# A change to a kernel

A Trainium2 kernel in raw Bass. Each change is traced through the code before it is run; then its result is given, and at the end why.

## The inputs

The reference program's inputs, by name, type and shape:

~~~text
dense_ctx: float32 [512, 16]
ids: int32 [512, 32]
tbl_0: float32 [1250, 32]
tbl_1: float32 [12500, 32]
tbl_2: float32 [125000, 32]
tbl_3: float32 [12500, 32]
tbl_4: float32 [125000, 32]
tbl_5: float32 [12500, 32]
tbl_6: float32 [12500, 32]
tbl_7: float32 [1000, 32]
tbl_8: float32 [1000, 32]
tbl_9: float32 [12500, 32]
tbl_10: float32 [1000, 32]
tbl_11: float32 [125000, 32]
tbl_12: float32 [125000, 32]
tbl_13: float32 [12500, 32]
tbl_14: float32 [125000, 32]
tbl_15: float32 [125000, 32]
tbl_16: float32 [1000, 32]
tbl_17: float32 [1000, 32]
tbl_18: float32 [12500, 32]
tbl_19: float32 [1000, 32]
tbl_20: float32 [125000, 32]
tbl_21: float32 [1250, 32]
tbl_22: float32 [1000, 32]
tbl_23: float32 [1000, 32]
tbl_24: float32 [1250, 32]
tbl_25: float32 [1250, 32]
tbl_26: float32 [1250, 32]
tbl_27: float32 [1250, 32]
tbl_28: float32 [1000, 32]
tbl_29: float32 [1250, 32]
tbl_30: float32 [1250, 32]
tbl_31: float32 [1000, 32]
W_top1: float32 [272, 512]
b_top1: float32 [512]
W_top2: float32 [512, 256]
b_top2: float32 [256]
W_top3: float32 [256, 1]
L0_rec_filter_0: float32 [1, 1024, 128]
L0_rec_filter_1: float32 [1, 4096, 128]
~~~

## The kernel

This version passes the check below.

~~~python
from contextlib import ExitStack
import numpy as np
import concourse.bass as bass
from concourse import mybir
BATCH, FIELDS, DIM, MAPS = 512, 32, 32, 128
DENSE, HID1, HID2 = 16, 512, 256
P = 128
TILES = BATCH // P
D_GROUP = 4
GROUPS_TILE = DIM // D_GROUP
GROUPS = TILES * GROUPS_TILE
CHUNKS = GROUPS * D_GROUP
SHIFTS = FIELDS // 2
TAIL = FIELDS // 2
KQ = SHIFTS * FIELDS // P
BANK = 512
H_BANK = BANK // MAPS
HQ = FIELDS // H_BANK
TAIL_ROWS = 4 * TAIL
ACT_BANKS = (0, 2, 4, 6)
DVE_BANKS = tuple(hq for hq in range(HQ) if hq not in ACT_BANKS)
ACT_C, DVE_C = len(ACT_BANKS), len(DVE_BANKS)
ACT_N, DVE_N = D_GROUP * ACT_C, D_GROUP * DVE_C
ACT_RING, DVE_RING, PROD_RING = 2, 4, 2 * ACT_C
STT_N = DVE_N * H_BANK
SUM_N = 2 * D_GROUP
assert ACT_C == 4 and ACT_N % ACT_RING == 0 and DVE_N % DVE_RING == 0 and ACT_N % PROD_RING == 0
TURN_AT = (2, 7)
EVACUATE_AT = (3, 0)
PAIRS_AT = {(0, 3): 0, (0, 5): 1, (0, 7): 2, (1, 3): 3}
LOADS = 2 * (P // FIELDS)
L1_AT = {(1, 1): 0, (1, 5): 1, (2, 1): 2, (2, 5): 3, (2, 7): 4}
HIGH_AT, LOW_AT = (3, 0), (3, 1)
BLOCKS = 4
F_BLOCK = FIELDS // BLOCKS
GATHER_CHUNKS = 22
EARLY = slice(0, TILES - 1)
LATE = slice(TILES - 1, TILES)
def mlp_part(tiles):
    return 0 if tiles == EARLY else 1
def cin_tower(nc, dense, ids, tables, w_top1, b_top1, w_top2, b_top2, w_top3, w0_a, w0_b, w1, out):
    f32, f32r, i32 = mybir.dt.float32, mybir.dt.float32r, mybir.dt.int32
    ALU, ACT = mybir.AluOpType, mybir.ActivationFunctionType
    with ExitStack() as ctx:
        def sb(name, shape, dt=f32):
            return ctx.enter_context(nc.sbuf_tensor("sb_" + name, shape, dt))
        def sem(name):
            return ctx.enter_context(nc.semaphore(name))
        ids_sb = sb("ids", [P, TILES, FIELDS], i32)
        ids_next = sb("ids_next", [P, FIELDS], i32)
        rows_next = sb("rows_next", [P, FIELDS, DIM])
        emb = sb("emb", [P, DIM, FIELDS])
        xs = sb("xs", [P, 2, D_GROUP, FIELDS])
        tail_raw = sb("tail_raw", [P, D_GROUP, TAIL])
        tails = sb("tails", [P, 2, D_GROUP * TAIL_ROWS], f32r)
        tails_t = sb("tails_t", [P, 2 * P], f32r)
        x_rows = sb("x_rows", [P, 2, P])
        x_t = sb("x_t", [P, P])
        x_own = sb("x_own", [P, D_GROUP * P])
        pairs = sb("pairs", [P, KQ, D_GROUP * P])
        w0m = sb("w0m", [P, KQ, MAPS])
        w0m_b = sb("w0m_b", [P, KQ, MAPS])
        w0t = sb("w0t", [P, MAPS])
        w0t_b = sb("w0t_b", [P, MAPS])
        w0t_hi = sb("w0t_hi", [P, MAPS], f32r)
        w0t_r = sb("w0t_r", [P, 2, MAPS], f32r)
        ident = sb("ident", [P, P])
        ident_r = sb("ident_r", [P, P], f32r)
        c1_hi = sb("c1_hi", [P, 2, D_GROUP * P], f32r)
        c1_lo = sb("c1_lo", [P, 2, D_GROUP * P], f32r)
        w1_raw = sb("w1_raw", [P, FIELDS, MAPS])
        w1_hi = sb("w1_hi", [P, FIELDS * MAPS], f32r)
        w1_lo = sb("w1_lo", [P, FIELDS * MAPS], f32r)
        prod = sb("prod", [P, PROD_RING, BANK])
        gpair = sb("gpair", [P, 2 * BANK])
        gsum = sb("gsum", [P, D_GROUP, BANK])
        gfold = sb("gfold", [P, D_GROUP, BANK // 2])
        acc = sb("acc", [P, 2, D_GROUP, 2 * MAPS])
        c2 = sb("c2", [P, D_GROUP, MAPS])
        s1 = sb("s1", [P, TILES, D_GROUP * P])
        s2 = sb("s2", [P, TILES, D_GROUP * MAPS])
        wt1 = sb("wt1", [P, 2, HID1])
        wt1_d = sb("wt1_d", [DENSE, HID1])
        wt2 = sb("wt2", [P, HID1 // P, HID2])
        wt3 = sb("wt3", [P, HID2 // P])
        bt1 = sb("bt1", [P, HID1 // P])
        bt2 = sb("bt2", [P, HID2 // P])
        dense_sb = sb("dense", [P, TILES, DENSE])
        dense_t = sb("dense_t", [DENSE, BATCH])
        f1 = sb("f1", [P, BATCH])
        f2b = sb("f2b", [P, TILES, MAPS])
        f2 = sb("f2", [P, BATCH])
        s_half = sb("s_half", [P, 2, TILES, 2 * P])
        h1 = sb("h1", [P, HID1 // P, BATCH])
        h2 = sb("h2", [P, HID2 // P, BATCH])
        y_sb = sb("y", [1, BATCH])
        banks = [ctx.enter_context(nc.psum_tensor(f"bank{i}", [P, BANK], f32)) for i in range(8)]
        ps_turn, ps_c1 = banks[0], banks[1]
        ps_act, ps_dve = banks[2:2 + ACT_RING], banks[2 + ACT_RING:]
        ids_in, w0_in, w1_in, mlp_in = map(sem, ("ids_in", "w0_in", "w1_in", "mlp_in"))
        sums_zeroed = sem("sums_zeroed")
        ids_staged, emb_first, emb_ready, settled = map(sem, ("ids_staged", "emb_first", "emb_ready", "settled"))
        gathered = [sem(f"gathered_{i}") for i in range(BLOCKS)]
        ident_steps, ident_ready, w0_steps, w1_hi_ready, w1_lo_ready = map(sem, ("ident_steps", "ident_ready", "w0_steps", "w1_hi_ready", "w1_lo_ready"))
        xs_ready, row_steps, pairs_ready, tail_used = map(sem, ("xs_ready", "row_steps", "pairs_ready", "tail_used"))
        turned, evacuated, l1_done = map(sem, ("turned", "evacuated", "l1_done"))
        written, spread, sp_settled = map(sem, ("written", "spread", "sp_settled"))
        hi_ready, lo_ready, c1_free = map(sem, ("hi_ready", "lo_ready", "c1_free"))
        act_full, dve_full, products, stt_done = map(sem, ("act_full", "dve_full", "products", "stt_done"))
        sums, folded, final_steps = map(sem, ("sums", "folded", "final_steps"))
        mlp_fold, mlp_turned, mlp_copied = map(sem, ("mlp_fold", "mlp_turned", "mlp_copied"))
        h1_full, h1_ready, h2_full, h2_ready = map(sem, ("h1_full", "h1_ready", "h2_full", "h2_ready"))
        y_full, y_ready, stored = map(sem, ("y_full", "y_ready", "stored"))
        ROW_STEPS = 4
        W0_DMAS, MLP_DMAS = 4, 7
        turned_x = nc.dram_tensor("turned_x", (2, 2 * FIELDS, D_GROUP * P), f32).ap()
        block = ctx.enter_context(nc.Block())
        @block.sync
        def _(sp):
            sp.dma_start(ids_sb[:, :, :], ids.rearrange("(t p) f -> p t f", p=P)).then_inc(ids_in, 16)
            sp.dma_start(w1_raw[:, :, :], w1.rearrange("(h m) n -> m h n", m=MAPS)).then_inc(w1_in, 16)
            sp.dma_start(wt1[:, :, :], w_top1[0:2 * P, :].rearrange("(k p) n -> p k n", p=P)).then_inc(mlp_in, 16)
            sp.dma_start(wt1_d[:, :], w_top1[2 * P:2 * P + DENSE, :]).then_inc(mlp_in, 16)
            sp.dma_start(wt2[:, :, :], w_top2.rearrange("(k p) n -> p k n", p=P)).then_inc(mlp_in, 16)
            sp.dma_start(wt3[:, :], w_top3.rearrange("(k p) o -> p (k o)", p=P),
                         allow_slow_non_contiguous=True).then_inc(mlp_in, 16)
            sp.dma_start(bt1[:, :], b_top1.rearrange("(k p) -> p k", p=P),
                         allow_slow_non_contiguous=True).then_inc(mlp_in, 16)
            sp.dma_start(bt2[:, :], b_top2.rearrange("(k p) -> p k", p=P),
                         allow_slow_non_contiguous=True).then_inc(mlp_in, 16)
            sp.dma_start(dense_sb[:, :, :], dense.rearrange("(t p) f -> p t f", p=P)).then_inc(mlp_in, 16)
            def spread_rows(n, parity):
                slot, row = turned_x[parity], D_GROUP * P
                if not isinstance(n, int) or n >= 2:
                    sp.wait_ge(spread, 16 * LOADS * (n - 1))
                    sp.sem_inc(sp_settled, 1)
                sp.wait_ge(evacuated, 2 * n + 1)
                sp.sem_inc(sp_settled, 1)
                for half in range(2):
                    dst = bass.AP(slot.tensor, slot.offset + half * FIELDS * row, [[P, D_GROUP], [row, FIELDS], [1, P]])
                    sp.dma_start(dst, x_t[:, :]).then_inc(written, 16)
                sp.wait_ge(written, 32 * (n + 1))
                sp.sem_inc(sp_settled, 1)
                if not isinstance(n, int) or n >= 1:
                    sp.wait_ge(pairs_ready, KQ * n)
                    sp.sem_inc(sp_settled, 1)
                for a in range(P // FIELDS):
                    sp.dma_start(x_own[a * FIELDS:(a + 1) * FIELDS, :], slot[0:FIELDS, :]).then_inc(spread, 16)
                if not isinstance(n, int) or n >= 1:
                    sp.wait_ge(l1_done, n)
                    sp.sem_inc(sp_settled, 1)
                for a in range(P // FIELDS):
                    src = bass.AP(slot.tensor, slot.offset + a * row, [[row, FIELDS], [P // FIELDS * row, KQ], [1, row]])
                    sp.dma_start(pairs[a * FIELDS:(a + 1) * FIELDS, :, :], src).then_inc(spread, 16)
            spread_rows(0, 0)
            spread_rows(1, 1)
            with sp.Fori(1, GROUPS // 2) as i:
                spread_rows(2 * i, 0)
                spread_rows(2 * i + 1, 1)
            sp.wait_ge(y_ready, 2)
            sp.dma_start(out.rearrange("b o -> o b"), y_sb[:, :]).then_inc(stored, 16)
            sp.wait_ge(stored, 16)
        @block.gpsimd
        def _(pool):
            def wait(semaphore, value):
                if not isinstance(value, int) or value > 0:
                    pool.wait_ge(semaphore, value)
            def settle():
                pool.sem_inc(settled, 1)
            def gather(src_ids, f):
                nc.gpsimd.indirect_dma_start(
                    out=rows_next[:, f, :], out_offset=None, in_=tables[f],
                    in_offset=bass.IndirectOffsetOnAxis(ap=src_ids, axis=0)).then_inc(gathered[f // F_BLOCK], 16)
            def switch_tile(t):
                for block_sem in gathered:
                    pool.wait_ge(block_sem, 16 * F_BLOCK * (t + 1))
                pool.wait_ge(xs_ready, GROUPS_TILE * t)
                pool.wait_ge(row_steps, ROW_STEPS * GROUPS_TILE * t)
                settle()
                nc.gpsimd.tensor_copy(emb[:, :, :], rows_next[:, :, :].rearrange("p f d -> p d f")).then_inc(emb_ready, 1)
                pool.wait_ge(emb_ready, t)
                settle()
            def stage_rows(n, parity, d0):
                x = emb[:, d0:d0 + D_GROUP, :]
                twice = lambda ap: ap.unsqueeze(2).to_broadcast([P, D_GROUP, 2, TAIL])
                x_a, x_b = twice(x[:, :, 0:TAIL]), twice(x[:, :, TAIL:2 * TAIL])
                slots = tails[:, parity, :].rearrange("p (d a s h) -> p d a s h", d=D_GROUP, a=2, s=2)
                wait(row_steps, ROW_STEPS * n)
                settle()
                nc.gpsimd.tensor_copy(x_rows[:, parity, :].rearrange("p (d f) -> p d f", d=D_GROUP), x).then_inc(row_steps, 1)
                nc.gpsimd.tensor_tensor(out=tail_raw[:, :, :], in0=x[:, :, 0:TAIL], in1=x[:, :, TAIL:2 * TAIL],
                                        op=ALU.mult).then_inc(row_steps, 1)
                nc.gpsimd.tensor_tensor(out=slots[:, :, :, 0, :], in0=x_a, in1=x_b, op=ALU.mult).then_inc(row_steps, 1)
                pool.wait_ge(row_steps, ROW_STEPS * n + 3)
                nc.gpsimd.tensor_tensor(out=slots[:, :, :, 1, :], in0=twice(tail_raw[:, :, :]),
                                        in1=slots[:, :, :, 0, :].bitcast(f32), op=ALU.subtract).then_inc(row_steps, 1)
            def stage_scalars(d0, parity):
                nc.gpsimd.tensor_copy(xs[:, parity, :, :], emb[:, d0:d0 + D_GROUP, 0:FIELDS]).then_inc(xs_ready, 1)
            def add_products(g, c):
                wait(sums, SUM_N * g + 2 * c)
                if c == 0:
                    wait(folded, g)
                pool.wait_ge(products, ACT_N * g + ACT_C * (c + 1))
                both = prod[:, (c % 2) * ACT_C:(c % 2 + 1) * ACT_C, :].rearrange("p k n -> p (k n)")
                nc.gpsimd.tensor_tensor(out=gpair[:, :], in0=both[:, 0:2 * BANK], in1=both[:, 2 * BANK:4 * BANK],
                                        op=ALU.add).then_inc(sums, 1)
                pool.wait_ge(sums, SUM_N * g + 2 * c + 1)
                nc.gpsimd.tensor_tensor(out=gsum[:, c, :], in0=gpair[:, 0:BANK], in1=gpair[:, BANK:2 * BANK],
                                        op=ALU.add).then_inc(sums, 1)
            def fold(g):
                pool.wait_ge(sums, SUM_N * (g + 1))
                wait(final_steps, 3 * g)
                nc.gpsimd.tensor_tensor(out=gfold[:, :, :], in0=gsum[:, :, 0:BANK // 2], in1=gsum[:, :, BANK // 2:BANK],
                                        op=ALU.add).then_inc(folded, 1)
            nc.gpsimd.memset(ident[:, :], 0.0).then_inc(ident_steps, 1)
            pool.wait_ge(ident_steps, 1)
            nc.gpsimd.affine_select(out=ident[:, :], in_=ident[:, :], compare_op=ALU.not_equal, fill=1.0, base=0,
                                    pattern=[[-1, P]], channel_multiplier=1).then_inc(ident_steps, 1)
            pool.wait_ge(ids_in, 16)
            for f in range(FIELDS):
                gather(ids_sb[:, 0, f:f + 1], f)
            pool.wait_ge(emb_first, BLOCKS)
            stage_rows(0, 0, 0)
            stage_scalars(0, 0)
            stage_rows(1, 1, D_GROUP)
            def batch_tile(t, last):
                for j in range(GROUPS_TILE):
                    g = GROUPS_TILE * t + j
                    for c in range(D_GROUP):
                        q = D_GROUP * j + c
                        if not last:
                            if q == 0:
                                nc.gpsimd.tensor_copy(ids_next[:, :], ids_sb[:, t + 1, :]).then_inc(ids_staged, 1)
                                pool.wait_ge(ids_staged, t + 1)
                                settle()
                            if q < GATHER_CHUNKS:
                                for f in range(q * FIELDS // GATHER_CHUNKS, (q + 1) * FIELDS // GATHER_CHUNKS):
                                    gather(ids_next[:, f:f + 1], f)
                        if c == 1 and not (last and j == GROUPS_TILE - 1):
                            wait(products, ACT_N * g)
                            wait(stt_done, STT_N * g)
                            settle()
                            stage_scalars(D_GROUP * ((j + 1) % GROUPS_TILE), (j + 1) % 2)
                        if c == 1 and not (last and j >= GROUPS_TILE - 2):
                            if j == GROUPS_TILE - 2:
                                switch_tile(t + 1)
                            pool.wait_ge(turned, g + 1)
                            stage_rows(g + 2, j % 2, D_GROUP * ((j + 2) % GROUPS_TILE))
                        add_products(g, c)
                    fold(g)
            batch_tile(0, False)
            with pool.Fori(1, TILES - 1) as t:
                batch_tile(t, False)
            batch_tile(TILES - 1, True)
        @block.tensor
        def _(pe):
            def turn(n, parity):
                pe.wait_ge(row_steps, ROW_STEPS * (n + 1))
                if not isinstance(n, int) or n >= 1:
                    pe.wait_ge(evacuated, 2 * n)
                nc.tensor.transpose(ps_turn[:, 0:P], x_rows[:, parity, :], ident[:, :])
                for j in range(2):
                    last = nc.tensor.transpose(ps_turn[:, (j + 1) * P:(j + 2) * P].bitcast(f32r),
                                               tails[:, parity, j * P:(j + 1) * P], ident_r[:, :])
                last.then_inc(turned, 1)
            def layer1(n, step):
                if step == 0:
                    pe.wait_ge(evacuated, 2 * n + 2)
                    if not isinstance(n, int) or n >= 1:
                        pe.wait_ge(c1_free, n)
                    by_parity = ps_c1[:, :].rearrange("p (j s b) -> p s j b", s=2, b=P)
                    for s in range(2):
                        last = nc.tensor.matmul(by_parity[:, s], w0t_r[:, s, :], tails_t[:, :], start=s == 0, stop=False)
                    last.then_inc(tail_used, 1)
                else:
                    kq = step - 1
                    pe.wait_ge(pairs_ready, KQ * n + step)
                    last = nc.tensor.matmul(ps_c1[:, :], w0m[:, kq, :], pairs[:, kq, :], start=False, stop=step == KQ)
                    if step == KQ:
                        last.then_inc(l1_done, 1)
            def group(g, parity, first=False, before_last=False, last=False):
                pe.wait_ge(hi_ready, g + 1)
                pe.wait_ge(lo_ready, g + 1)
                for c in range(D_GROUP):
                    hi, lo = (x[:, parity, c * P:(c + 1) * P] for x in (c1_hi, c1_lo))
                    for hq in range(HQ):
                        if last and (c, hq) == (3, 0):
                            turn_features(EARLY)
                        if (c, hq) == TURN_AT and not (last or before_last):
                            turn(g + 2, parity)
                        if not last:
                            if (c, hq) in L1_AT:
                                layer1(g + 1, L1_AT[c, hq])
                        if hq in ACT_BANKS:
                            k = ACT_C * c + ACT_BANKS.index(hq)
                            if not (first and k < ACT_RING):
                                pe.wait_ge(products, ACT_N * g + k + 1 - ACT_RING)
                            bank, full = ps_act[k % ACT_RING], act_full
                        else:
                            k = DVE_C * c + DVE_BANKS.index(hq)
                            if not (first and k < DVE_RING):
                                pe.wait_ge(stt_done, STT_N * g + H_BANK * (k + 1 - DVE_RING))
                            bank, full = ps_dve[k % DVE_RING], dve_full
                        cols = slice(hq * BANK, (hq + 1) * BANK)
                        nc.tensor.matmul(bank[:, :], hi, w1_hi[:, cols], start=True, stop=False)
                        nc.tensor.matmul(bank[:, :], hi, w1_lo[:, cols], start=False, stop=False)
                        nc.tensor.matmul(bank[:, :], lo, w1_hi[:, cols], start=False, stop=True).then_inc(full, 1)
            def turn_features(tiles):
                part = mlp_part(tiles)
                if part == 0:
                    pe.wait_ge(mlp_in, 16 * MLP_DMAS)
                else:
                    pe.wait_ge(h2_ready, HID2 // P)
                for i, t in enumerate(range(tiles.start, tiles.stop)):
                    last = nc.tensor.transpose(ps_turn[0:DENSE, i * P:(i + 1) * P], dense_sb[:, t, :], ident[:, :])
                last.then_inc(mlp_turned, 1)
                pe.wait_ge(mlp_fold, 4 * (part + 1))
                for i, t in enumerate(range(tiles.start, tiles.stop)):
                    last = nc.tensor.transpose(ps_c1[:, i * P:(i + 1) * P], f2b[:, t, :], ident[:, :])
                last.then_inc(mlp_turned, 1)
            def mlp(tiles):
                part, cols = mlp_part(tiles), slice(tiles.start * P, tiles.stop * P)
                n = cols.stop - cols.start
                pe.wait_ge(mlp_copied, 2 * (part + 1))
                for m in range(HID1 // P):
                    if m == 2:
                        pe.wait_ge(products, ACT_N * GROUPS)
                    if m == 2 and part:
                        pe.wait_ge(y_ready, part)
                    maps, bank = slice(m * P, (m + 1) * P), banks[m]
                    nc.tensor.matmul(bank[:, 0:n], wt1[:, 0, maps], f1[:, cols], start=True, stop=False)
                    nc.tensor.matmul(bank[:, 0:n], wt1[:, 1, maps], f2[:, cols], start=False, stop=False)
                    nc.tensor.matmul(bank[:, 0:n], wt1_d[:, maps], dense_t[:, cols], start=False, stop=True).then_inc(h1_full, 1)
                for m in range(HID2 // P):
                    for k in range(HID1 // P):
                        if m == 0:
                            pe.wait_ge(h1_ready, HID1 // P * part + max(k, 1) + 1)
                        last = nc.tensor.matmul(banks[m][:, 0:n], wt2[:, k, m * P:(m + 1) * P], h1[:, k, cols],
                                                start=k == 0, stop=k == HID1 // P - 1)
                    last.then_inc(h2_full, 1)
                for k in range(HID2 // P):
                    pe.wait_ge(h2_ready, HID2 // P * part + k + 1)
                    last = nc.tensor.matmul(banks[2][0:1, 0:n], wt3[:, k:k + 1], h2[:, k, cols], start=k == 0, stop=k == HID2 // P - 1)
                last.then_inc(y_full, 1)
            pe.wait_ge(ident_steps, 2)
            pe.wait_ge(ident_ready, 1)
            turn(0, 0)
            turn(1, 1)
            pe.wait_ge(w0_steps, 7)
            for step in range(KQ + 1):
                layer1(0, step)
            pe.wait_ge(w1_hi_ready, 1)
            pe.wait_ge(w1_lo_ready, 1)
            group(0, 0, first=True)
            with pe.Fori(0, (GROUPS - 2) // 2 - 1) as i:
                group(2 * i + 1, 1)
                group(2 * i + 2, 0)
            group(GROUPS - 3, 1)
            group(GROUPS - 2, 0, before_last=True)
            group(GROUPS - 1, 1, last=True)
            mlp(EARLY)
            turn_features(LATE)
            mlp(LATE)
        @block.scalar
        def _(act):
            for src, dst in (w0_a, w0m), (w0_b, w0m_b):
                act.dma_start(dst[:, :, :], src[0:KQ * P, :].rearrange("(k p) n -> p k n", p=P)).then_inc(w0_in, 16)
            for src, dst in (w0_a, w0t), (w0_b, w0t_b):
                repeated = bass.AP(src.tensor, src.offset + KQ * P * MAPS, [[0, P // TAIL], [MAPS, TAIL], [1, MAPS]])
                act.dma_start(dst[:, :], repeated).then_inc(w0_in, 16)
            act.wait_ge(w1_in, 16)
            nc.scalar.activation(w1_hi[:, :], w1_raw[:, :, :].rearrange("p h n -> p (h n)"), ACT.Copy).then_inc(w1_hi_ready, 1)
            def evacuate(n):
                later = not isinstance(n, int) or n >= 1
                act.wait_ge(turned, n + 1)
                if later:
                    act.wait_ge(written, 32 * n)
                nc.scalar.activation(x_t[:, :], ps_turn[:, 0:P], ACT.Copy).then_inc(evacuated, 1)
                if later:
                    act.wait_ge(tail_used, n)
                nc.scalar.activation(tails_t[:, :], ps_turn[:, P:3 * P], ACT.Copy).then_inc(evacuated, 1)
            def high_part(n, parity):
                act.wait_ge(l1_done, n + 1)
                nc.scalar.activation(c1_hi[:, parity, :], ps_c1[:, :], ACT.Relu).then_inc(hi_ready, 1)
            def group(g, parity, first=False, before_last=False, last=False):
                act.wait_ge(xs_ready, g + 1)
                for c in range(D_GROUP):
                    for hq in range(HQ):
                        if (c, hq) == EVACUATE_AT and not (last or before_last):
                            evacuate(g + 2)
                        if not last:
                            if (c, hq) == HIGH_AT:
                                high_part(g + 1, 1 - parity)
                        if hq not in ACT_BANKS:
                            continue
                        i = ACT_BANKS.index(hq)
                        k = ACT_C * c + i
                        if i == 0 and (c >= 2 or not first):
                            act.wait_ge(sums, SUM_N * g + 2 * (c - 2) + 1)
                        act.wait_ge(act_full, ACT_N * g + k + 1)
                        for j in range(H_BANK):
                            h = hq * H_BANK + j
                            cols = slice(j * MAPS, (j + 1) * MAPS)
                            last_product = nc.scalar.activation(prod[:, k % PROD_RING, cols], ps_act[k % ACT_RING][:, cols],
                                                                ACT.Copy, scale=xs[:, parity, c, h:h + 1])
                        last_product.then_inc(products, 1)
            def copy_features(tiles):
                part, cols = mlp_part(tiles), slice(tiles.start * P, tiles.stop * P)
                n = cols.stop - cols.start
                act.wait_ge(mlp_turned, 2 * part + 1)
                nc.scalar.activation(dense_t[:, cols], ps_turn[0:DENSE, 0:n], ACT.Copy).then_inc(mlp_copied, 1)
                act.wait_ge(mlp_turned, 2 * part + 2)
                nc.scalar.activation(f2[:, cols], ps_c1[:, 0:n], ACT.Copy).then_inc(mlp_copied, 1)
            evacuate(0)
            high_part(0, 0)
            evacuate(1)
            group(0, 0, first=True)
            with act.Fori(0, (GROUPS - 2) // 2 - 1) as i:
                group(2 * i + 1, 1)
                group(2 * i + 2, 0)
            group(GROUPS - 3, 1)
            group(GROUPS - 2, 0, before_last=True)
            group(GROUPS - 1, 1, last=True)
            copy_features(EARLY)
            for tiles in (EARLY, LATE):
                part, cols = mlp_part(tiles), slice(tiles.start * P, tiles.stop * P)
                n = cols.stop - cols.start
                if part:
                    copy_features(tiles)
                for m in range(HID1 // P):
                    act.wait_ge(h1_full, HID1 // P * part + m + 1)
                    nc.scalar.activation(h1[:, m, cols], banks[m][:, 0:n], ACT.Relu, bias=bt1[:, m:m + 1]).then_inc(h1_ready, 1)
                for m in range(HID2 // P):
                    act.wait_ge(h2_full, HID2 // P * part + m + 1)
                    nc.scalar.activation(h2[:, m, cols], banks[m][:, 0:n], ACT.Relu, bias=bt2[:, m:m + 1]).then_inc(h2_ready, 1)
                act.wait_ge(y_full, part + 1)
                nc.scalar.activation(y_sb[:, cols], banks[2][0:1, 0:n], ACT.Copy).then_inc(y_ready, 1)
        @block.vector
        def _(dve):
            nc.vector.memset(s1[:, :, :], 0.0).then_inc(sums_zeroed, 1)
            nc.vector.memset(s2[:, :, :], 0.0).then_inc(sums_zeroed, 1)
            dve.wait_ge(ident_steps, 2)
            nc.vector.tensor_copy(ident_r[:, :], ident[:, :]).then_inc(ident_ready, 1)
            dve.wait_ge(w0_in, 16 * W0_DMAS)
            nc.vector.memset(w0m_b[0:FIELDS, 0, :], 0.0).then_inc(w0_steps, 1)
            nc.vector.tensor_tensor(out=w0t[:, :], in0=w0t[:, :], in1=w0t_b[:, :], op=ALU.add).then_inc(w0_steps, 1)
            dve.wait_ge(w0_steps, 2)
            nc.vector.tensor_tensor(out=w0m[:, :, :], in0=w0m[:, :, :], in1=w0m_b[:, :, :], op=ALU.add)
            nc.vector.tensor_copy(w0t_hi[:, :], w0t[:, :])
            dve.wait_ge(sums_zeroed, 1)
            nc.vector.tensor_copy(w0t_r[:, :, :].rearrange("p s m -> p (s m)"), s1[:, 0, 0:2 * MAPS]).then_inc(w0_steps, 1)
            dve.wait_ge(w0_steps, 3)
            for s in range(2):
                rows = slice(s * TAIL_ROWS, (s + 1) * TAIL_ROWS)
                nc.vector.tensor_copy(w0t_r[rows, s, :], w0t[rows, :]).then_inc(w0_steps, 1)
            dve.wait_ge(w0_steps, 5)
            for s in range(2):
                rows = slice(s * TAIL_ROWS + TAIL_ROWS // 2, (s + 1) * TAIL_ROWS)
                nc.vector.tensor_tensor(out=w0t_r[rows, s, :], in0=w0t[rows, :], in1=w0t_hi[rows, :].bitcast(f32),
                                        op=ALU.subtract).then_inc(w0_steps, 1)
            dve.wait_ge(w1_hi_ready, 1)
            nc.vector.tensor_tensor(out=w1_lo[:, :], in0=w1_raw[:, :, :].rearrange("p h n -> p (h n)"),
                                    in1=w1_hi[:, :].bitcast(f32), op=ALU.subtract).then_inc(w1_lo_ready, 1)
            for i in range(BLOCKS):
                fields = slice(i * F_BLOCK, (i + 1) * F_BLOCK)
                dve.wait_ge(gathered[i], 16 * F_BLOCK)
                nc.vector.tensor_copy(emb[:, :, fields], rows_next[:, fields, :].rearrange("p f d -> p d f")).then_inc(emb_first, 1)
            def make_pairs(n, kq):
                if kq == 0:
                    dve.wait_ge(spread, 16 * LOADS * (n + 1))
                nc.vector.tensor_tensor(out=pairs[:, kq, :], in0=pairs[:, kq, :], in1=x_own[:, :],
                                        op=ALU.mult).then_inc(pairs_ready, 1)
            def low_part(n, parity, tile):
                dve.wait_ge(hi_ready, n + 1)
                nc.vector.scalar_tensor_tensor(out=c1_lo[:, parity, :], in0=ps_c1[:, :], scalar=0.0,
                                               in1=c1_hi[:, parity, :].bitcast(f32), op0=ALU.max,
                                               op1=ALU.subtract).then_inc(lo_ready, 1)
                dve.wait_ge(c1_free, n)
                nc.vector.scalar_tensor_tensor(out=s1[:, tile, :], in0=ps_c1[:, :], scalar=0.0, in1=s1[:, tile, :],
                                               op0=ALU.max, op1=ALU.add).then_inc(c1_free, 1)
            def finish(n, parity, tile, step):
                if step == 0:
                    dve.wait_ge(folded, n + 1)
                    nc.vector.tensor_tensor(out=acc[:, parity, :, :], in0=acc[:, parity, :, :], in1=gfold[:, :, :],
                                            op=ALU.add).then_inc(final_steps, 1)
                elif step == 1:
                    dve.wait_ge(final_steps, 3 * n + 1)
                    nc.vector.tensor_tensor(out=c2[:, :, :], in0=acc[:, parity, :, 0:MAPS],
                                            in1=acc[:, parity, :, MAPS:2 * MAPS], op=ALU.add).then_inc(final_steps, 1)
                else:
                    dve.wait_ge(final_steps, 3 * n + 2)
                    nc.vector.scalar_tensor_tensor(out=s2[:, tile, :], in0=c2[:, :, :].rearrange("p d n -> p (d n)"),
                                                   scalar=0.0, in1=s2[:, tile, :], op0=ALU.max,
                                                   op1=ALU.add).then_inc(final_steps, 1)
            def group(g, parity, tile_next, tile_before, first=False, last=False):
                dve.wait_ge(xs_ready, g + 1)
                for c in range(D_GROUP):
                    if c == D_GROUP - 1 and not first:
                        dve.wait_ge(final_steps, 3 * g)
                    i = 0
                    for hq in range(HQ):
                        if (c, hq) in PAIRS_AT and not last:
                            make_pairs(g + 1, PAIRS_AT[c, hq])
                        if (c, hq) == LOW_AT and not last:
                            low_part(g + 1, 1 - parity, tile_next)
                        if last and (c, hq) == (2, 0):
                            fold_features(EARLY)
                        if hq in ACT_BANKS:
                            continue
                        k = DVE_C * c + DVE_BANKS.index(hq)
                        if c == 1 and not first and k > DVE_C:
                            finish(g - 1, 1 - parity, tile_before, k - DVE_C - 1)
                        dve.wait_ge(dve_full, DVE_N * g + k + 1)
                        bank = ps_dve[k % DVE_RING]
                        for j in range(H_BANK):
                            h = hq * H_BANK + j
                            half = acc[:, parity, c, (i % 2) * MAPS:(i % 2 + 1) * MAPS]
                            source = bank[:, j * MAPS:(j + 1) * MAPS]
                            x_h = xs[:, parity, c, h:h + 1]
                            if i < 2:
                                ins = nc.vector.tensor_scalar(half, source, x_h, None, ALU.mult)
                            else:
                                dve.wait_ge(stt_done, STT_N * g + H_BANK * k + j - 1)
                                ins = nc.vector.scalar_tensor_tensor(out=half, in0=source, scalar=x_h, in1=half,
                                                                     op0=ALU.mult, op1=ALU.add)
                            ins.then_inc(stt_done, 1)
                            i += 1
            def fold_features(tiles):
                part = mlp_part(tiles)
                f1_t = f1[:, :].rearrange("p (t b) -> p t b", t=TILES)
                for m, (src, dst) in enumerate(((s2, f2b[:, tiles, :]), (s1, f1_t[:, tiles, :]))):
                    nc.vector.tensor_tensor(out=s_half[:, m, tiles, :], in0=src[:, tiles, 0:2 * P],
                                            in1=src[:, tiles, 2 * P:4 * P], op=ALU.add).then_inc(mlp_fold, 1)
                    dve.wait_ge(mlp_fold, 4 * part + 2 * m + 1)
                    nc.vector.tensor_tensor(out=dst, in0=s_half[:, m, tiles, 0:P], in1=s_half[:, m, tiles, P:2 * P],
                                            op=ALU.add).then_inc(mlp_fold, 1)
            dve.wait_ge(sums_zeroed, 2)
            for kq in range(KQ):
                make_pairs(0, kq)
            low_part(0, 0, 0)
            group(0, 0, 0, 0, first=True)
            with dve.Fori(0, (GROUPS - 2) // 2) as i:
                group(2 * i + 1, 1, (i + 1) // 4, i // 4)
                group(2 * i + 2, 0, (2 * i + 3) // 8, (2 * i + 1) // 8)
            group(GROUPS - 1, 1, None, TILES - 1, last=True)
            dve.wait_ge(stt_done, STT_N * GROUPS)
            for step in range(3):
                finish(GROUPS - 1, 1, TILES - 1, step)
            dve.wait_ge(final_steps, 3 * GROUPS)
            fold_features(LATE)
def kernel(**inputs):
    import concourse.bacc as bacc
    from concourse.bass_utils import run_bass_kernel_spmd
    nc = bacc.Bacc("TRN2", target_bir_lowering=False, num_devices=1)
    h, k = np.arange(FIELDS)[None, :], np.arange(SHIFTS + 1)[:, None]
    other = (h + k) % FIELDS
    rows_a = (h * FIELDS + other).reshape(-1)[:SHIFTS * FIELDS + TAIL]
    rows_b = (other * FIELDS + h).reshape(-1)[:SHIFTS * FIELDS + TAIL]
    filter_0 = np.asarray(inputs["L0_rec_filter_0"])[0]
    arrays = {"dense_ctx": inputs["dense_ctx"], "ids": inputs["ids"]}
    arrays |= {f"tbl_{f}": inputs[f"tbl_{f}"] for f in range(FIELDS)}
    arrays |= {name: inputs[name] for name in ("W_top1", "b_top1", "W_top2", "b_top2", "W_top3")}
    arrays |= {"w0_a": filter_0[rows_a], "w0_b": filter_0[rows_b],
               "w1": np.asarray(inputs["L0_rec_filter_1"])[0]}
    arrays = {name: np.ascontiguousarray(a) for name, a in arrays.items()}
    ap = {name: nc.dram_tensor(name, a.shape, mybir.dt.from_np(a.dtype), kind="ExternalInput").ap()
          for name, a in arrays.items()}
    y = nc.dram_tensor("y", (BATCH, 1), mybir.dt.float32, kind="ExternalOutput").ap()
    cin_tower(nc, ap["dense_ctx"], ap["ids"], [ap[f"tbl_{f}"] for f in range(FIELDS)], ap["W_top1"], ap["b_top1"],
              ap["W_top2"], ap["b_top2"], ap["W_top3"], ap["w0_a"], ap["w0_b"], ap["w1"], y)
    r = run_bass_kernel_spmd(nc, [arrays], core_ids=[0])
    return r.results[0]["y"]
~~~

## The check

Each version is built for the chip and then run in the instruction-level simulator with its race detector on. The run must end, and the outputs must be finite and agree with the reference within bounds. A version can fail by a data race, a semaphore race, a deadlock, NaN or inf, wrong values, a read of memory that it has not written, or a refusal by the build. The simulator fills memory that was never written with NaN and refuses most reads of bytes that still belong to an earlier tile.

## Change 1, to the kernel above

~~~diff
--- before.py
+++ after.py
@@ -28,7 +28,6 @@
 TURN_AT = (2, 7)
 EVACUATE_AT = (3, 0)
 PAIRS_AT = {(0, 3): 0, (0, 5): 1, (0, 7): 2, (1, 3): 3}
-LOADS = 2 * (P // FIELDS)
 L1_AT = {(1, 1): 0, (1, 5): 1, (2, 1): 2, (2, 5): 3, (2, 7): 4}
 HIGH_AT, LOW_AT = (3, 0), (3, 1)
 BLOCKS = 4
@@ -104,7 +103,8 @@
         ident_steps, ident_ready, w0_steps, w1_hi_ready, w1_lo_ready = map(sem, ("ident_steps", "ident_ready", "w0_steps", "w1_hi_ready", "w1_lo_ready"))
         xs_ready, row_steps, pairs_ready, tail_used = map(sem, ("xs_ready", "row_steps", "pairs_ready", "tail_used"))
         turned, evacuated, l1_done = map(sem, ("turned", "evacuated", "l1_done"))
-        written, spread, sp_settled = map(sem, ("written", "spread", "sp_settled"))
+        written, own_spread, sp_settled = map(sem, ("written", "own_spread", "sp_settled"))
+        spread = [sem(f"spread_{kq}") for kq in range(KQ)]
         hi_ready, lo_ready, c1_free = map(sem, ("hi_ready", "lo_ready", "c1_free"))
         act_full, dve_full, products, stt_done = map(sem, ("act_full", "dve_full", "products", "stt_done"))
         sums, folded, final_steps = map(sem, ("sums", "folded", "final_steps"))
@@ -132,8 +132,9 @@
             def spread_rows(n, parity):
                 slot, row = turned_x[parity], D_GROUP * P
                 if not isinstance(n, int) or n >= 2:
-                    sp.wait_ge(spread, 16 * LOADS * (n - 1))
-                    sp.sem_inc(sp_settled, 1)
+                    for loaded in (own_spread, *spread):
+                        sp.wait_ge(loaded, 16 * (n - 1))
+                        sp.sem_inc(sp_settled, 1)
                 sp.wait_ge(evacuated, 2 * n + 1)
                 sp.sem_inc(sp_settled, 1)
                 for half in range(2):
@@ -144,14 +145,14 @@
                 if not isinstance(n, int) or n >= 1:
                     sp.wait_ge(pairs_ready, KQ * n)
                     sp.sem_inc(sp_settled, 1)
-                for a in range(P // FIELDS):
-                    sp.dma_start(x_own[a * FIELDS:(a + 1) * FIELDS, :], slot[0:FIELDS, :]).then_inc(spread, 16)
+                own = bass.AP(slot.tensor, slot.offset, [[0, P // FIELDS], [row, FIELDS], [1, row]])
+                sp.dma_start(x_own[:, :], own).then_inc(own_spread, 16)
                 if not isinstance(n, int) or n >= 1:
                     sp.wait_ge(l1_done, n)
                     sp.sem_inc(sp_settled, 1)
-                for a in range(P // FIELDS):
-                    src = bass.AP(slot.tensor, slot.offset + a * row, [[row, FIELDS], [P // FIELDS * row, KQ], [1, row]])
-                    sp.dma_start(pairs[a * FIELDS:(a + 1) * FIELDS, :, :], src).then_inc(spread, 16)
+                for kq in range(KQ):
+                    src = bass.AP(slot.tensor, slot.offset + kq * P // FIELDS * row, [[row, P // FIELDS], [row, FIELDS], [1, row]])
+                    sp.dma_start(pairs[:, kq, :], src).then_inc(spread[kq], 16)
             spread_rows(0, 0)
             spread_rows(1, 1)
             with sp.Fori(1, GROUPS // 2) as i:
@@ -244,7 +245,7 @@
                         if c == 1 and not (last and j >= GROUPS_TILE - 2):
                             if j == GROUPS_TILE - 2:
                                 switch_tile(t + 1)
-                            pool.wait_ge(turned, g + 1)
+                            pool.wait_ge(turned, 2 * g + 2)
                             stage_rows(g + 2, j % 2, D_GROUP * ((j + 2) % GROUPS_TILE))
                         add_products(g, c)
                     fold(g)
@@ -255,10 +256,11 @@
         @block.tensor
         def _(pe):
             def turn(n, parity):
-                pe.wait_ge(row_steps, ROW_STEPS * (n + 1))
+                pe.wait_ge(row_steps, ROW_STEPS * n + 1)
                 if not isinstance(n, int) or n >= 1:
                     pe.wait_ge(evacuated, 2 * n)
-                nc.tensor.transpose(ps_turn[:, 0:P], x_rows[:, parity, :], ident[:, :])
+                nc.tensor.transpose(ps_turn[:, 0:P], x_rows[:, parity, :], ident[:, :]).then_inc(turned, 1)
+                pe.wait_ge(row_steps, ROW_STEPS * (n + 1))
                 for j in range(2):
                     last = nc.tensor.transpose(ps_turn[:, (j + 1) * P:(j + 2) * P].bitcast(f32r),
                                                tails[:, parity, j * P:(j + 1) * P], ident_r[:, :])
@@ -372,10 +374,11 @@
             nc.scalar.activation(w1_hi[:, :], w1_raw[:, :, :].rearrange("p h n -> p (h n)"), ACT.Copy).then_inc(w1_hi_ready, 1)
             def evacuate(n):
                 later = not isinstance(n, int) or n >= 1
-                act.wait_ge(turned, n + 1)
+                act.wait_ge(turned, 2 * n + 1)
                 if later:
                     act.wait_ge(written, 32 * n)
                 nc.scalar.activation(x_t[:, :], ps_turn[:, 0:P], ACT.Copy).then_inc(evacuated, 1)
+                act.wait_ge(turned, 2 * n + 2)
                 if later:
                     act.wait_ge(tail_used, n)
                 nc.scalar.activation(tails_t[:, :], ps_turn[:, P:3 * P], ACT.Copy).then_inc(evacuated, 1)
@@ -467,7 +470,8 @@
                 nc.vector.tensor_copy(emb[:, :, fields], rows_next[:, fields, :].rearrange("p f d -> p d f")).then_inc(emb_first, 1)
             def make_pairs(n, kq):
                 if kq == 0:
-                    dve.wait_ge(spread, 16 * LOADS * (n + 1))
+                    dve.wait_ge(own_spread, 16 * (n + 1))
+                dve.wait_ge(spread[kq], 16 * (n + 1))
                 nc.vector.tensor_tensor(out=pairs[:, kq, :], in0=pairs[:, kq, :], in1=x_own[:, :],
                                         op=ALU.mult).then_inc(pairs_ready, 1)
             def low_part(n, parity, tile):
~~~

### Trace

1. Hunks in order.
 - `LOADS` goes.
 - `spread` becomes `own_spread` plus four `spread_{kq}`.
 - The opening wait of `spread_rows` becomes five waits of `16 * (n - 1)`, each with an `sp_settled` increment.
 - Four `x_own` loads become one with a zero-stride source. Four `pairs` loads by `a` become four by `kq`.
 - Pool waits `turned >= 2 * g + 2`.
 - In `turn`, the first transpose (x_rows into `ps_turn[:, 0:P]`, bank 0) starts at `row_steps >= 4n+1` and increments `turned`. The tails transposes follow a wait for `4(n+1)`.
 - `evacuate` waits `turned >= 2n+1` for x_t and `2n+2` for tails_t.
 - `make_pairs` waits `own_spread` at kq 0 and `spread[kq]` each time.

2. Names. `LOADS` had two users, `spread_rows` and `make_pairs`, and both are rewritten. Every later `spread` is indexed or unpacked as a list. The semaphores go from 48 to 52, against the 256 on the core, of which some are reserved.

3. Contents of `pairs`. Formerly partition a*32+f at kq read slot row a + f + 4kq. The new source has offset `kq * P // FIELDS * row`, which evaluates to (kq*128)//32*512 = 4kq rows, then steps `[row, 4], [row, 32], [1, row]`. Partition a*32+f again gets row a+f+4kq. The largest row is 3+31+12 = 46, inside the 64 rows. The data are the same.

4. Contents of `x_own`. `[[0, 4], [row, 32], [1, row]]` gives partition a*32+f slot row f, as before. A source may repeat bytes. The element count 4*32*512 equals 128*512, and the w0t load already uses a zero-step three-dim source against `[128, 128]`. The outer dim of 4 limits the DMA to four engines, which affects speed only.

5. Can two loads on one semaphore be in flight together, so that partial increments meet a wait? Load n into `x_own` follows `sp.wait_ge(pairs_ready, KQ * n)`. DVE reaches 4n only after `own_spread >= 16n` and each `spread[kq] >= 16n`. With n=1, DVE saw 16 on all five before pairs_ready reached 4. With n=31, it saw 496. The previous load has therefore fully landed before the next one is issued on each semaphore. For the opening wait at n=2 the threshold is 16, exactly load 0, and load 1 was issued after 16 had been reached. Each threshold has one set of increments that can meet it.

6. DRAM slot reuse. Slot n%2 was read by loads n-2. All five semaphores must be at 16(n-1) before the slot is rewritten, which covers all five readers. Overwriting `x_own` waits for pairs_ready 4n, and overwriting `pairs` for `l1_done >= n`. `make_pairs(n, 1..3)` runs after kq 0 on DVE, whose sequencer has already passed the own_spread wait. These buffers are ordered.

7. Does `row_steps >= 4n+1` really mean the x_rows copy? `stage_rows(n)` first waits for 4n, then issues the copy first. Pool's queue is FIFO per core and an instruction completes only when all eight cores have finished their share, so the copy's increment comes first. For n=0 the value is 1; for n=16 it is 65. PE reads x_rows only after that.

8. Counts of `turned`. turn(0) gives 1 and 2, turn(1) gives 3 and 4, turn(31) gives 63 and 64. Pool at group g needs 2g+2, the end of turn(g), before `stage_rows(g + 2)` overwrites the same parity of x_rows and tails. At g=0 it waits for 2. No other reader of `turned` exists, so the doubling is consistent.

9. Liveness. PE's second wait in `turn` is for Pool steps that need only row_steps and earlier turns. ACT's second wait in `evacuate` needs the tails transposes, which do not wait for this evacuation. No cycle arises.

10. Bank 0 between PE and ACT. ACT now does `act.wait_ge(turned, 2 * n + 1)` and reads `ps_turn[:, 0:P]` on all 128 partitions. PE, after incrementing `turned` to 2n+1, waits only on `row_steps >= ROW_STEPS * (n + 1)` and writes `ps_turn[:, P:3 * P]`. Both ranges lie in `banks[0]`, bytes 0-511 and 512-1535 of one 2 KiB bank, in all four quadrants.
 Does any other line order them? The evacuated wait before the first transpose is for 2n, the previous turn. row_steps comes from Pool, whose `stage_rows(n)` does not depend on evacuate(n). On ACT's side, `written >= 32n` concerns the previous DMA. For n=0 nothing else stands between them: ACT may read as soon as turned is 1 while PE starts its tails transposes once row_steps is 4.
 For a middle turn, n=g+2, PE reaches (2,7) with all four row steps probably done, so the three transposes go out in a row. ACT at (3,0) has passed `act_full` for k=11, which was issued at (2,6), before the turn. That wait orders nothing about the tails transposes.
 The last turn, n=31 in group 29, is the same.

11. Weight of step 10. The Trainium skill's PSUM page says a TensorE write and a ScalarE read on one bank and quadrant at once collide even at disjoint columns, and that PSUM must be guarded by bank and quadrant rather than by address. The old single increment, after the last transpose, kept ACT out of bank 0 until PE had finished. The split removes that order. In time the two may often miss each other: in turn(0) Pool's remaining tail products probably outlast the short ACT read, and in the loop ACT is usually behind PE. The missing order is nevertheless present in every turn.

12. Could the transposes' written-bits hurt the first block? A tails transpose clears bits, not data, in the bank, and nothing accumulates in `ps_turn` during the turns, so the values stay right.

13. The DMA rewrite, the semaphore counts and the addresses hold. The one unclosed place is bank 0: the ACT read after `turned >= 2n+1` against the PE tails transposes, first possible at n=0. It gives no wrong bytes in an address-only view, so a pass remains possible if only overlapping bytes are compared. With bank conflicts counted as races, the forecast is a PSUM bank conflict between PE and ACT on bank 0.

Verdict before the run: it fails with a data race (chance of passing: 27 in 100).

### Result

The version failed with a data race.

~~~text
PsumBankConflict: PSUM bank conflict (core 0): PE WRITE(bank0) and the earlier Activation READ(bank0) both use PSUM bank 0, partitions 0-31, and nothing orders them: the earlier instruction is Activation instruction #6 and engine PE is only synchronized with Activation instructions through #5.
Prior Instruction I-2850 : ACT Activation wait:S[turned]>=1 out=[dt.float32@sb_x_t_set:[[128, 128], [1, 128]]] in=[dt.float32@bank0_set:[[512, 128], [1, 128]], 0, 1, 0] func=ActivationFunctionType.Copy  update:S[evacuated]++1
Current Instruction I-1705 :  PE Matmult wait:S[row_steps]>=4 out=[dt.float32r@bank0_set+128:[[512, 128], [1, 128]]] in=[dt.float32r@sb_ident_r_set:[[128, 128], [1, 128]], dt.float32r@sb_tails_set:[[512, 128], [1, 128]]] start_tensor_calc=True stop_tensor_calc=True is_transpose=True tile_size=(128, 128) tile_position=(0, 0) 
~~~

## Trying a fix

Step 10 found it: Activation instruction #6 is the x_t read after `turned>=1`, and the PE Matmult after `row_steps>=4` is the first tails transpose, both on bank 0. Before the tails, PE must wait for that evacuation; `evacuate(1)` must therefore precede `high_part(0, 0)`.

~~~diff
--- before.py
+++ after.py
@@ -262,4 +262,5 @@
                 nc.tensor.transpose(ps_turn[:, 0:P], x_rows[:, parity, :], ident[:, :]).then_inc(turned, 1)
                 pe.wait_ge(row_steps, ROW_STEPS * (n + 1))
+                pe.wait_ge(evacuated, 2 * n + 1)
                 for j in range(2):
                     last = nc.tensor.transpose(ps_turn[:, (j + 1) * P:(j + 2) * P].bitcast(f32r),
@@ -416,6 +417,6 @@
                 nc.scalar.activation(f2[:, cols], ps_c1[:, 0:n], ACT.Copy).then_inc(mlp_copied, 1)
             evacuate(0)
+            evacuate(1)
             high_part(0, 0)
-            evacuate(1)
             group(0, 0, first=True)
             with act.Fori(0, (GROUPS - 2) // 2 - 1) as i:
~~~

The wait for `2 * n + 1` puts every tails transpose after its x_t read. Its risk is deadlock: turn(1) precedes layer1(0), so `high_part(0, 0)` ahead of `evacuate(1)` would close a cycle; the swap opens it. In the loop, ACT reaches (3,0) with products PE issued before (2,7). A pass is likely, unless the first fault hid another in the new loads or counts. Chance of passing: 86 in 100.

The patched version passed the check.

The run confirms that the added wait closes the bank 0 fault and that the order ends without deadlock; the patched version was not run on a chip. It cures the fault, giving up the overlap of the tails transposes with the x_t copy: at (2,7) PE now waits for ACT's (3,0). The swap also puts `high_part(0, 0)` behind `evacuate(1)`. Neither hunk was run alone.

## Why change 1 failed

The deciding rule is that two engines need an order between their uses of one PSUM bank and quadrant, even at disjoint columns; it comes from the message and the Trainium skill's PSUM page. In the first kernel the only increment of `turned` followed the last transpose, so ACT's read came after every PE write of that turn. The page measures a TensorE write against a ScalarE read as `PSUM_COLLISION` with mostly wrong read data, so on a chip the x_t copy can come out wrong whenever the two overlap in time.

The trace in hindsight. Step 10 decided it, with the pair and the n=0 waits; step 11 supplied the bank rule.

Step 8 is false in "No other reader of `turned` exists": ACT's `evacuate` waits on it at 2n+1 and 2n+2. Those waits were adapted too, so the counts hold.

Step 9 is false in "need only row_steps and earlier turns": Pool reaches `stage_rows(g + 2)` after waits on `products` and `stt_done`, and at a tile switch on `gathered` and `xs_ready`. Its account of ACT's second wait holds for the failing version; in the patched version the tails transposes do wait for the x_t copy, which is why the prologue order had to change.

Step 11 is false in "present in every turn": at n=1 the failing version runs `evacuate(1)` after `high_part(0, 0)`, whose wait for `l1_done >= 1` is met only by a matmul that PE issues after the tails transposes of `turn(1)`, so that pair was ordered. At n=0 and from n=2 on the order is missing.

Steps 10 and 11 guess at timing with "probably". The result settles step 13's doubt: the checker compares banks, not only overlapping bytes.

To carry over. When one completion increment over several accesses by one engine to a PSUM bank is split so that another engine can start early, check that the remaining accesses to that bank and quadrant are ordered against the other engine's access, before it or after it, even at disjoint columns.
